# Moving the third weight part of the one-hot build from the Vector engine to the Scalar engine, with a smaller index table and new handshakes

A Trainium2 kernel in raw Bass, reviewed for correctness before it was run.

## The reference

~~~python
import numpy as np
import jax
import jax.numpy as jnp
def _softmax(x, axis=-1):
    return jax.nn.softmax(x, axis=axis)
def _gelu(x):
    return jax.nn.gelu(x, approximate=True)
def _silu(x):
    return jax.nn.silu(x)
def _sigmoid(x):
    return jax.nn.sigmoid(x)
def _layernorm(x, axis=-1, eps=1e-05):
    m = jnp.mean(x, axis=axis, keepdims=True)
    v = jnp.var(x, axis=axis, keepdims=True)
    return (x - m) / jnp.sqrt(v + eps)
def _scatter_add(tgt, idx, src, axis=0):
    return tgt.at[idx].add(src)
def _segment_sum(src, seg, n):
    return jax.ops.segment_sum(src, seg, n)
kernel_name = 'mk_gnn_preln_d2_gnn_r8_89a80f'
def setup_inputs(seed: int=0):
    np.random.seed(seed)
    _w = jnp.asarray
    def _rec_inputs():
        import jax
        import jax.numpy as jnp
        _gk = jax.random.key(seed)
        x = -0.0005121 + 1.001 * jax.random.normal(jax.random.fold_in(_gk, 1), (6250, 64), jnp.float32)
        _s = jax.random.randint(jax.random.fold_in(_gk, 2), (100000,), 0, 6250, jnp.int32)
        _d = jax.random.randint(jax.random.fold_in(_gk, 3), (100000,), 0, 6250, jnp.int32)
        _loop = jnp.arange(6250, dtype=jnp.int32)
        src = jnp.concatenate([_s, _d, _loop])
        dst = jnp.concatenate([_d, _s, _loop])
        _o = jnp.argsort(dst, stable=True)
        src = src[_o]
        dst = dst[_o]
        edge_attr_64 = 0.000189758 + 1.00013 * jax.random.normal(jax.random.fold_in(_gk, 11), (206250, 64), jnp.float32)
        edge_weight = jax.random.uniform(jax.random.fold_in(_gk, 13), (206250,), jnp.float32, 0.0, 0.999998)
        return (x, src, dst, edge_attr_64, edge_weight)
    x, src, dst, edge_attr_64, edge_weight = _rec_inputs()
    def _L0_gnn_setup():
        import jax, jax.numpy as jnp
        import numpy as np
        N, E = (6250, 100000)
        NODE_D, EDGE_D, HID = (64, 64, 64)
        key = jax.random.key(seed)
        ks = jax.random.split(key, 12)
        node_features = jax.random.normal(ks[0], (N, NODE_D), dtype=jnp.float32)
        edge_index = jax.random.randint(ks[1], (2, E), 0, N, dtype=jnp.int64)
        edge_features = jax.random.normal(ks[2], (E, EDGE_D), dtype=jnp.float32)
        s = 0.05
        W1 = jax.random.normal(ks[3], (NODE_D + EDGE_D, HID), dtype=jnp.float32) * s
        b1 = jax.random.normal(ks[4], (HID,), dtype=jnp.float32) * s
        W2 = jax.random.normal(ks[5], (HID, HID), dtype=jnp.float32) * s
        b2 = jax.random.normal(ks[6], (HID,), dtype=jnp.float32) * s
        U1 = jax.random.normal(ks[7], (NODE_D + HID, HID), dtype=jnp.float32) * s
        c1 = jax.random.normal(ks[8], (HID,), dtype=jnp.float32) * s
        U2 = jax.random.normal(ks[9], (HID, NODE_D), dtype=jnp.float32) * s
        c2 = jax.random.normal(ks[10], (NODE_D,), dtype=jnp.float32) * s
        return {'node_features': node_features, 'edge_index': edge_index, 'edge_features': edge_features, 'W1': W1, 'b1': b1, 'W2': W2, 'b2': b2, 'U1': U1, 'c1': c1, 'U2': U2, 'c2': c2}
    _L0_gnn_all = _L0_gnn_setup()
    _L0_gnn_in = {k: v for k, v in _L0_gnn_all.items() if k in ('W1', 'b1', 'W2', 'b2', 'U1', 'c1', 'U2', 'c2')}
    del _L0_gnn_all
    def _L1_gnn_setup():
        import jax, jax.numpy as jnp
        import numpy as np
        N_NODES = 6250
        N_EDGES = 100000
        D_FEAT = 64
        key = jax.random.key(seed)
        k1, k2, k3 = jax.random.split(key, 3)
        x = jax.random.normal(k1, (N_NODES, D_FEAT), dtype=jnp.float32)
        eidx = jax.random.randint(k2, (2, N_EDGES), 0, N_NODES, dtype=jnp.int64)
        enorm = jax.random.uniform(k3, (N_EDGES,), dtype=jnp.float32)
        return {'x': x, 'eidx': eidx, 'enorm': enorm}
    _L1_gnn_all = _L1_gnn_setup()
    _L1_gnn_in = {k: v for k, v in _L1_gnn_all.items() if k in ()}
    del _L1_gnn_all
    return {'x': x, 'src': src, 'dst': dst, 'edge_attr_64': edge_attr_64, 'edge_weight': edge_weight, 'L0_gnn_W1': _L0_gnn_in['W1'], 'L0_gnn_b1': _L0_gnn_in['b1'], 'L0_gnn_W2': _L0_gnn_in['W2'], 'L0_gnn_b2': _L0_gnn_in['b2'], 'L0_gnn_U1': _L0_gnn_in['U1'], 'L0_gnn_c1': _L0_gnn_in['c1'], 'L0_gnn_U2': _L0_gnn_in['U2'], 'L0_gnn_c2': _L0_gnn_in['c2']}
def reference(x, src, dst, edge_attr_64, edge_weight, L0_gnn_W1, L0_gnn_b1, L0_gnn_W2, L0_gnn_b2, L0_gnn_U1, L0_gnn_c1, L0_gnn_U2, L0_gnn_c2):
    import jax
    import jax.numpy as jnp
    def _L0_gnn_ref(node_features, edge_index, edge_features, W1, b1, W2, b2, U1, c1, U2, c2):
        import jax, jax.numpy as jnp
        import numpy as np
        N, E = (6250, 100000)
        NODE_D, EDGE_D, HID = (64, 64, 64)
        src = edge_index[0]
        dst = edge_index[1]
        src_features = node_features[src]
        msg_input = jnp.concatenate([src_features, edge_features], axis=-1)
        h = jax.nn.relu(msg_input @ W1 + b1)
        messages = h @ W2 + b2
        aggregated = jax.ops.segment_sum(messages, dst, num_segments=node_features.shape[0])
        update_input = jnp.concatenate([node_features, aggregated], axis=-1)
        g = jax.nn.relu(update_input @ U1 + c1)
        new_node_features = g @ U2 + c2
        return new_node_features
    def _L1_gnn_ref(x, eidx, enorm):
        import jax, jax.numpy as jnp
        import numpy as np
        N_NODES = 6250
        N_EDGES = 100000
        D_FEAT = 64
        sidx, tidx = (eidx[0], eidx[1])
        message = x[sidx] * enorm[:, None]
        res = jax.ops.segment_sum(message, tidx, num_segments=x.shape[0])
        return res
    edge_index = jnp.stack([src, dst])
    h = jnp.maximum(_layernorm(x, axis=-1), 0.0)
    x = x + _L0_gnn_ref(h, edge_index, edge_attr_64, L0_gnn_W1, L0_gnn_b1, L0_gnn_W2, L0_gnn_b2, L0_gnn_U1, L0_gnn_c1, L0_gnn_U2, L0_gnn_c2)
    h = jnp.maximum(_layernorm(x, axis=-1), 0.0)
    x = x + _L1_gnn_ref(h, edge_index, edge_weight)
    return x
_drawn_inputs = setup_inputs
def setup_inputs(seed=0):
    import zlib
    import numpy as np
    out = dict(_drawn_inputs(seed))
    spreads = {}
    factors = {'edge_attr_64': 3.034, 'L0_gnn_c1': 4.032, 'L0_gnn_b1': 2.75}
    for name, (base, spread) in spreads.items():
        noise = np.random.default_rng([zlib.crc32(name.encode()), seed]).standard_normal(out[name].shape)
        drawn = base * np.exp(spread * noise) if base else spread * noise
        out[name] = jnp.asarray(drawn.astype(out[name].dtype))
    for name, factor in factors.items():
        out[name] = (out[name] * factor).astype(out[name].dtype)
    return out
~~~

## The kernel before

This version passed the check below.

Parts that the change does not touch are left out, as marked.

~~~python
from contextlib import ExitStack
import concourse.bass as bass
from concourse import mybir
ALU = mybir.AluOpType
ACT = mybir.ActivationFunctionType
F32 = mybir.dt.float32
I32 = mybir.dt.int32
BF16 = mybir.dt.bfloat16
F16 = mybir.dt.float16
AX_X = mybir.AxisListType.X
ds = bass.ds
P = 128
D = 64
T = 8
GE = P * T
W = 40
RING = 3
TWO = 2
NP = 125
BLK = 5
CN = NP * BLK
BC = BLK * D
WT = 6
PARTS = 3
DEG = 96
FAR = -20000.0
ROUND = 12582912.0
SLACK = 31.0
WB = 144
STAGE = 4
QUAD = 4
LATE = 2
BACK = 4
SPLIT = 3
PIECES = 10
SLOTS = 4
ALONE = 6
def steps(eng, count, unroll, body):
# ... lines 39 to 41 left out
    with eng.Fori(1, count // unroll) as turn:
        for slot in range(unroll):
            body(turn * unroll + slot, slot)
def piped(eng, count, unroll, stages, between=None, alone=None):
    assert count % unroll == 0
    longest = max(lag for lag, _ in stages)
# ... lines 48 to 89 left out
def build(nc, x, src, dst, edge_attr, edge_weight, w1, b1, w2, b2, u1, c1, u2, c2, out):
    N = x.shape[0]
    E = src.shape[0]
    NB = N // NP
    CHUNKS = NB // BLK
    FULL = E // GE
    GROUPS = FULL + 1
    OVERLAP = FULL * GE - (E - GE)
    HALF = (GROUPS // 2 + 1, GROUPS // 2 - 1)
    BATCHES = GROUPS // 2
    TILES = GROUPS * T
    COLS = 2 * T * WT
    GC = T * WT
    ROW = NB * GC
    KEYS = NB * WT
    PARAMETERS = 9
    BADS = 2 * T + 6
    WINDOWS = -(-N // W)
# ... lines 108 to 110 left out
    SUMMED = [min(GROUPS, -int(-(CN * (c + 1) + SLACK) // per_group) + 1) for c in range(CHUNKS)]
    READY = [SUMMED[c] + 6 for c in range(CHUNKS)]
    QUADS = GROUPS // QUAD
    GAP = 4
# ... lines 115 to 118 left out
    LATE_AT, LATE_STEP, LATE_FRONT = {}, [], []
    late_of = [[] for _ in range(QUADS)]
    for s in range(GROUPS):
# ... lines 122 to 124 left out
        while waiting and len(LATE_AT[s]) < 2:
# ... lines 126 to 130 left out
            assert not late_of[q] or LATE_STEP[late_of[q][-1]] + 3 <= s
            LATE_FRONT.append(late_of[q][-1] if late_of[q] else None)
            late_of[q].append(n)
            LATE_STEP.append(s)
            LATE_AT[s].append((n, c, q))
    LATE_QUAD = [q for s in range(GROUPS) for _, _, q in LATE_AT[s]]
# ... lines 137 to 146 left out
    FIRST_PIECE = [sum(len(pieces(i)) for i in range(b)) for b in range(BATCHES + 1)]
    STEP = int(per_group)
    def window(b):
        return 2 * STEP * (b - 1)
    SHIFT = WB - 2 * STEP
    LAST_BATCH = [max(b for b in range(BATCHES) if b == 0 or window(b) < CN * (c + 1)) for c in range(CHUNKS)]
    assert all(window(b) + WB <= N + W for b in range(BATCHES))
    table1 = nc.dram_tensor("table1", (N, D), F32, kind="Internal").ap()
    table2 = nc.dram_tensor("table2", (N, D), F32, kind="Internal").ap()
    adjacency = nc.dram_tensor("adjacency", (GROUPS, P, ROW), F32, kind="Internal").ap()
    partial = nc.dram_tensor("partial", (P, BATCHES * COLS), F32, kind="Internal").ap()
    QCOLS = QUAD * GC
    CW = BLK * GC
    assert all(multiplied(b) > 0 for b in range(BATCHES))
    with ExitStack() as ctx:
        def sb(name, shape, dt=F32):
            return ctx.enter_context(nc.sbuf_tensor(name, shape, dt))
        def psum(name, shape):
            return ctx.enter_context(nc.psum_tensor(name, shape, F32))
        def sem(name):
            return ctx.enter_context(nc.semaphore(name))
# ... lines 168 to 200 left out
        t_bad = sb("t_bad", [P, 2, T])
        base = sb("base", [P, 2])
        least = sb("least", [P, 2])
        lowest = sb("lowest", [P, 2])
# ... lines 205 to 209 left out
        fast_i = sb("fast_i", [P, 1], I32)
        base_row = sb("base_row", [1, GROUPS], I32)
        t_cols = sb("t_cols", [P, 2, P])
        col_off = sb("col_off", [P, 2, GC])
        node_off = sb("node_off", [P, BATCHES])
        idx = sb("idx", [P, GROUPS, T], I32)
        rel = sb("rel", [P, GROUPS, T])
        key = sb("key", [P, GROUPS, T], F16)
        lo = sb("lo", [P, GROUPS, T], F16)
        part = [sb(f"part{k}", [P, GROUPS, T], BF16) for k in range(PARTS)]
        rings = sb("rings", [P, 3 * TWO * T * D + TWO * T * (D + 1)])
        eaT = rings[:, 0:TWO * T * D].rearrange("p (s a e) -> p s a e", s=TWO, e=P)
        pre = rings[:, TWO * T * D:2 * TWO * T * D].rearrange("p (s t f) -> p s t f", s=TWO, f=D)
        lo_g = rings[:, 0:2 * GE].rearrange("g (h e) -> g h e", h=2)
        ea_ring = rings[:, 2 * TWO * T * D:3 * TWO * T * D].rearrange("p (s f) -> p s f", s=TWO)
        hid = rings[:, 3 * TWO * T * D:].rearrange("p (s t f) -> p s t f", s=TWO, f=D + 1)
        rows = sb("rows", [P, RING, T, D])
        hot = sb("hot", [P, TWO, T, W])
        h_stage = hot[0:NP, :, :, :].rearrange("p s t w -> p (s t w)").rearrange("p (s f) -> p s f", s=2)
        hot_sum = sb("hot_sum", [P, TWO, W])
        key_now = sb("key_now", [P, T])
        QW = 2 * P
        KW = 2 * KEYS
        bld = sb("bld", [P, 2 * (QW + PARTS * QW + KW)])
        bld_bf = bld[:, :].bitcast(BF16)
        assert 2 * GROUPS * T <= 2 * (QW + PARTS * QW + KW) and PIECES * 4 * BLK * GC <= STAGE * ROW
        def quad(at, n):
            return bld_bf[:, 2 * at:2 * at + 4 * n].rearrange("p (e t) -> p e t", t=4)
        hot_eq = [quad(s * QW, P) for s in range(2)]
        hot_w = [[quad(2 * QW + s * (PARTS * QW + KW) + k * QW, P) for k in range(PARTS)] for s in range(2)]
        hot_key = [bld_bf[:, 2 * at:2 * at + 4 * KEYS].rearrange("p (t c) -> p t c", t=4)
                   for at in (2 * QW + PARTS * QW, 2 * QW + 2 * PARTS * QW + KW)]
        wgt = bld[:, 0:GROUPS * T].rearrange("p (g t) -> p g t", t=T)
        w_left = bld[:, GROUPS * T:2 * GROUPS * T].rearrange("p (g t) -> p g t", t=T)
        s_back = bld[:, 0:SLOTS * COLS].rearrange("p (s c) -> p s c", s=SLOTS)
        u_side = bld[:, 512:512 + 2 * P].rearrange("p (s c) -> p s c", s=2)
        u_turn = bld[:, 768:768 + 2 * D].rearrange("p (s f) -> p s f", s=2)
        place_hot = bld[:, 896:896 + 4 * WB].rearrange("p (s c) -> p s c", s=2)
        iota_key = sb("iota_key", [P, KEYS], F16)
        iota_lo = sb("iota_lo", [P, P, 4], F16)
        assert STAGE * ROW + 2 * COLS + 2 * QCOLS <= 10 * GE
        s_stage = stage[:, STAGE * ROW:STAGE * ROW + 2 * COLS].rearrange("p (s c) -> p s c", s=2)
        late_piece = sb("late_piece", [P, LATE, QUAD * CW])
        late_own = sb("late_own", [P, 2, QCOLS])
        late_sum = [late_own[:, 0, :], late_own[:, 1, :]] + [
            stage[:, STAGE * ROW + 2 * COLS + i * QCOLS:STAGE * ROW + 2 * COLS + (i + 1) * QCOLS] for i in range(2)]
        assert len(late_sum) == BACK
        ident = sb("ident", [P, P])
        ones = sb("ones", [P, P])
        iota = sb("iota", [P, 2 * WB])
        eps = sb("eps", [P, 1])
        w1a = sb("w1a", [D + 1, D])
        w1b2 = sb("w1b2", [P, P])
        w2b = sb("w2b", [D + 1, D])
        w2bT = sb("w2bT", [D, D + 1])
        w2u = sb("w2u", [D + 1, D])
        w2u_twice = sb("w2u_twice", [P, D])
        b2_cols = sb("b2_cols", [D, D])
        u1_deg = sb("u1_deg", [DEG + 1, D])
        u1a = u1_deg[0:D + 1, :]
# ... lines 270 to 340 left out
        ln_rstd = sem("ln_rstd")
        h_staged = sem("h_staged")
        h_turned = sem("h_turned")
        hT_staged = sem("hT_staged")
        t1_made = sem("t1_made")
        t1_staged = sem("t1_staged")
        t1_stored = [sem(f"t1_stored{s}") for s in range(2)]
        gathered = [sem(f"gathered{s}") for s in range(RING)]
        ea_loaded = [sem(f"ea_loaded{s}") for s in range(TWO)]
        ea_turned = sem("ea_turned")
        eaT_kept = sem("eaT_kept")
        q_made = sem("q_made")
        pre_made = sem("pre_made")
        hid_made = sem("hid_made")
        hot_made = sem("hot_made")
        hot_summed = sem("hot_summed")
        acc_added = sem("acc_added")
        group_done = sem("group_done")
        eq_made = sem("eq_made")
        quad_made = sem("quad_made")
        tile_built = sem("tile_built")
        tile_kept = sem("tile_kept")
        adj_stored = [sem(f"adj_stored{s}") for s in range(STAGE)]
        direct_done = sem("direct_done")
        direct_kept = sem("direct_kept")
        late_loaded = [sem(f"late_loaded{s}") for s in range(LATE)]
        late_back = [sem(f"late_back{s}") for s in range(BACK)]
        late_stored = [sem(f"late_stored{s}") for s in range(BACK)]
        late_done = sem("late_done")
        late_kept = sem("late_kept")
        s_stored = [sem(f"s_stored{s}") for s in range(2)]
        g_made = sem("g_made")
        g_staged = sem("g_staged")
        up_made = sem("up_made")
        x1_made = sem("x1_made")
        h2_staged = sem("h2_staged")
        acc2_cleared = sem("acc2_cleared")
        pads_cleared = sem("pads_cleared")
        piece_loaded = [sem(f"piece_loaded{s}") for s in range(PIECES)]
        s_loaded = [sem(f"s_loaded{s}") for s in range(SLOTS)]
        piece_used = sem("piece_used")
# ... lines 382 to 420 left out
        def back_loads(n):
            return sum(LATE_FRONT[i] is not None or ready_for(2 * LATE_QUAD[i]) > 0
                       for i in range(n % BACK, n + 1, BACK))
        def half_of(bank, i):
# ... lines 425 to 437 left out
        def _(sp):
# ... lines 439 to 461 left out
            def load_late(n, c, q, fresh):
# ... lines 463 to 469 left out
                front = LATE_FRONT[n]
                if front is not None:
                    sp.wait_ge(late_stored[front % BACK], 16 * (front // BACK + 1))
                elif ready_for(2 * q):
                    for b in (2 * q, 2 * q + 1):
                        i = direct_upto(b)
                        sp.wait_ge(s_stored[i % 2], 16 * ((i + 1) // 2))
                if front is not None or ready_for(2 * q):
                    if n >= BACK:
                        sp.wait_ge(late_stored[n % BACK], 16 * (n // BACK))
# ... lines 480 to 550 left out
        def _(pool):
# ... lines 552 to 556 left out
            pool.wait_ge(pool_step, 3)
            pool.affine_select(out=ident[:, :], in_=ident[:, :], compare_op=ALU.not_equal, fill=1.0, base=0,
                               pattern=[[-1, P]], channel_multiplier=1).then_inc(consts_set, 1)
            pool.iota(iota[:, :], [[1, 2 * WB]], base=0, channel_multiplier=0,
                      allow_small_or_imprecise_dtypes=True).then_inc(consts_set, 1)
            pool.memset(bad[:, :], 0.0).then_inc(consts_set, 1)
# ... lines 563 to 572 left out
            for t in (t_base, t_max, t_min):
                pool.memset(t[:, :, :], 0.0).then_inc(consts_set, 1)
            pool.memset(base[:, :], 0.0).then_inc(consts_set, 1)
            pool.iota(least[:, :], [[HALF[0], 2]], base=-1, channel_multiplier=1,
                      allow_small_or_imprecise_dtypes=True).then_inc(consts_set, 1)
            pool.iota(lowest[:, :], [[STEP * HALF[0], 2]], base=-2 * STEP, channel_multiplier=STEP,
                      allow_small_or_imprecise_dtypes=True).then_inc(lowest_set, 1)
            pool.memset(t_cols[:, :, :], FAR).then_inc(consts_set, 1)
            pool.iota(col_off[:, :, :], [[STEP, 2], [0, T], [1, WT]], base=0, channel_multiplier=0,
                      allow_small_or_imprecise_dtypes=True).then_inc(consts_set, 1)
            pool.wait_ge(lowest_set, 1)
            pool.memset(lowest[0:1, 0:1], float(N + W - WB)).then_inc(lowest_set, 1)
            pool.wait_ge(consts_set, 13)
            pool.memset(nodes[D:DEG + 1, 0:N], 0.0).then_inc(pool_step, 1)
            pool.wait_ge(pool_step, 4)
            pool.memset(hT[D:D + 1, :], 1.0).then_inc(ones_set, 1)
            pool.wait_ge(ones_set, 1)
            pool.memset(sums1[:, :], 0.0).then_inc(consts_set, 1)
            pool.memset(hid[:, :, :, D:D + 1], 1.0).then_inc(consts_set, 1)
            pool.iota(iota_key[:, :], [[1, KEYS]], base=0, channel_multiplier=0,
                      allow_small_or_imprecise_dtypes=True).then_inc(iotas_set, 1)
            pool.iota(iota_lo[:, :, :], [[1, P], [0, 4]], base=0, channel_multiplier=0,
                      allow_small_or_imprecise_dtypes=True).then_inc(iotas_set, 1)
            pool.wait_ge(src_loaded, 80)
            for h in range(2):
                n = HALF[h]
                pool.tensor_copy(src_f[0:n, h, :], src_i[0:n, h, :]).then_inc(src_made, 1)
            for h in range(2):
                n = HALF[h]
                pool.wait_ge(src_made, h + 1)
                pool.tensor_scalar(hi_g[0:n, h, :], src_f[0:n, h, :], (NP - 1) / 2.0, 1.0 / NP, ALU.subtract,
                                   ALU.mult).then_inc(hi_made, 1)
            for h in range(2):
                n = HALF[h]
                pool.wait_ge(hi_made, h + 1)
                pool.tensor_scalar(hi_g[0:n, h, :], hi_g[0:n, h, :], ROUND, None, ALU.add).then_inc(hi_made, 1)
            for h in range(2):
                n = HALF[h]
                pool.wait_ge(hi_made, h + 3)
                pool.tensor_scalar(hi_g[0:n, h, :], hi_g[0:n, h, :], -ROUND, None, ALU.add).then_inc(hi_made, 1)
            def gather(table, g, slot):
                for t in range(T):
                    pool.indirect_dma_start(
                        out=rows[:, slot, t, :], out_offset=None, in_=table,
                        in_offset=bass.IndirectOffsetOnAxis(ap=idx[:, g, t:t + 1], axis=0),
                    ).then_inc(gathered[slot], 16)
# ... lines 619 to 645 left out
        def _(act):
# ... lines 647 to 651 left out
            def root(n):
                def body(c, slot):
                    wait_step(act, ln_var, c + (n - 1) * CHUNKS)
                    act.activation(of_chunk(std, c), of_chunk(var, c), ACT.Sqrt, bias=eps[0:NP, :],
                                   scale=1.0 / D).then_inc(ln_std, 1)
                return body
            load_groups(act, src_i, src, src_loaded)
# ... lines 659 to 662 left out
            def stage_hT(c, slot):
                wait_step(act, h_turned, c)
                act.copy(hT[0:D, ds(c * CN, CN)].rearrange("f (b n) -> f b n", n=NP),
                         wide(slot)[:, :, 0:NP]).then_inc(hT_staged, 1)
            def stage_t1(c, slot):
                wait_step(act, t1_made, c)
                act.copy(chunked(row_all, c), tall(slot)).then_inc(t1_staged, 1)
            def keep(j, to):
                h, q = j // 2 % 2, j % 2
                g0, n = first_of(h), HALF[h]
                act.wait_ge(table_turned, j + 1)
                act.copy(to[:, g0:g0 + n, 4 * q:4 * q + 4],
                         pair[3][:, j % 2, :].rearrange("p (t g) -> p g t", g=P)[:, 0:n, :]).then_inc(kept_act, 1)
            def keep_sources():
# ... lines 677 to 679 left out
            for j in range(4, 8):
                keep(j, lo)
            for j in range(8, 12):
                keep(j, wgt)
            act.wait_ge(base_turned, 2)
            for h in range(2):
                last = act.copy(base_row[:, first_of(h):first_of(h) + HALF[h]],
                                pair[3][0:1, 1, h * P:h * P + HALF[h]])
            last.then_inc(base_made, 1)
            for h in range(2):
                b0, n = first_of(h) // 2, HALF[h] // 2
                act.wait_ge(cols_turned, h + 1)
                turned = pair[2][:, h, 0:HALF[h]].rearrange("c (b o) -> c b o", o=2)
                for o in range(2):
                    last = act.copy(node_off[o * D:(o + 1) * D, b0:b0 + n], turned[o * D:(o + 1) * D, :, o])
            last.then_inc(cols_kept, 1)
            def keep_eaT(g, slot, bank):
                wait_step(act, ea_turned, g)
                wait_step(act, q_made, g - TWO)
                act.copy(eaT[:, slot, :, :].rearrange("p a e -> p (a e)"), bank).then_inc(eaT_kept, 1)
            def make_hid(g, slot):
                wait_step(act, pre_made, g)
                wait_step(act, group_done, g - TWO)
                act.activation(hid[:, slot, :, 0:D], pre[:, slot, :, :], ACT.Relu).then_inc(hid_made, 1)
            def keep_tile(g, t):
                i = g * T + t
                if t == 0 and g >= STAGE:
                    act.wait_ge(adj_stored[g % STAGE], 16 * (g // STAGE))
                    wait_count(act, direct_done, direct_upto((g - STAGE) // 2))
                act.wait_ge(tile_built, i + 1)
                act.copy(tiles[:, g % STAGE, :, t * WT:(t + 1) * WT],
                         build_bank[i % 3][:, 0:KEYS].rearrange("p (h w) -> p h w", w=WT)).then_inc(tile_kept, 1)
            def keep_partial(b):
                n = direct_upto(b)
                act.wait_ge(direct_done, n)
                if n > 2:
                    act.wait_ge(s_stored[n % 2], 16 * ((n - 1) // 2))
                act.copy(s_stage[:, n % 2, :], u_bank[0]).then_inc(direct_kept, 1)
            def relu_g(c, half):
                cols = (0, SPLIT * NP) if half == 0 else (SPLIT * NP, CN)
                act.wait_ge(g_made, 2 * c + half + 1)
                wait_count(act, up_made, c)
                act.activation(t_stage[0:D, 0, cols[0]:cols[1]], mid_bank[0:D, 0:cols[1] - cols[0]],
                               ACT.Relu).then_inc(g_staged, 1)
            def clear_sums(c):
                last = N + W if c == CHUNKS - 1 else (c + 1) * CN
                act.wait_ge(g_made, 2 * c + 2)
                act.activation(acc2[:, c * CN:last], ones[0:D, 0:1].to_broadcast([D, last - c * CN]), ACT.Copy,
                               scale=0.0).then_inc(acc2_cleared, 1)
            def fast_groups():
                act.wait_ge(table_turned, 20)
                keep_eaT(0, 0, ea_bank)
                keep_eaT(1, 1, ea_bank)
                for s in range(GROUPS + 6):
                    if s < GROUPS:
                        for t in range(3):
                            keep_tile(s, t)
                        make_hid(s, s % TWO)
                        for t in range(3, T):
                            keep_tile(s, t)
                        if s + 2 < GROUPS:
                            keep_eaT(s + 2, s % TWO, ea_bank)
                    if s % 2 == 1 and s >= 3:
                        b = (s - 3) // 2
                        if b < BATCHES and ready_for(b):
                            keep_partial(b)
                    for c in range(CHUNKS):
                        if s == SUMMED[c]:
                            relu_g(c, 0)
                        if s == SUMMED[c] + 1:
                            relu_g(c, 1)
                        if s == SUMMED[c] + 2:
                            clear_sums(c)
                        if s == SUMMED[c] + 3:
                            square(2)(c, 0)
                        if s == SUMMED[c] + 4:
                            root(2)(c, 0)
            def keep_turned(b):
                act.wait_ge(u_turned, b + 1)
                wait_count(act, f_made, b - 1)
                act.copy(u_turn[:, b % 2, :], turn_bank).then_inc(u_turn_kept, 1)
            def fast_end():
                for i in range(BATCHES):
# ... lines 763 to 768 left out
            def stage_a(c, slot):
                wait_step(act, a_turned, c - 2)
                act.copy(t_stage[0:D, slot, :], acc2[:, ds(c * CN, CN)]).then_inc(a_staged, 1)
            def slow_eaT(g, slot):
                keep_eaT(g, slot, pair[slot][:, 0, :])
# ... lines 774 to 778 left out
            with act.Else():
# ... lines 780 to 783 left out
                act.wait_ge(g_made, CHUNKS)
                act.activation(acc2, ones[0:D, 0:1].to_broadcast([D, N + W]), ACT.Copy,
                               scale=0.0).then_inc(acc2_cleared, 1)
                act.wait_ge(turn_made, 2)
                steps(act, CHUNKS, 2, stage_a)
        @block.tensor
        def _(pe):
# ... lines 791 to 850 left out
            for h in range(2):
                pe.transpose(pair[3][0:1, 1, h * P:h * P + HALF[h]], base[0:HALF[h], h:h + 1],
                             ident[0:HALF[h], 0:HALF[h]]).then_inc(base_turned, 1)
            pe.wait_ge(base_made, 1)
# ... lines 855 to 881 left out
            def segment(out, lhs, slot, hot_slot, m):
                for t in range(T):
                    last = pe.matmul(out[0:m, 0:W], lhs[:, slot, t, 0:m], hot[:, hot_slot, t, :],
                                     start=(t == 0), stop=(t == T - 1))
                return last
            def sum_hid(g, slot):
                wait_step(pe, hot_made, g)
                wait_step(pe, hid_made, g)
                wait_step(pe, acc_added, g - 1)
                for t in range(T):
                    pe.matmul(half_of(sum_bank, t)[:, 0:W], hid[:, slot, t, 0:D], hot[:, slot, t, :],
                              start=(t < 2), stop=(t >= T - 2))
                wait_step(pe, hot_summed, g)
                pe.matmul(sum_bank[D:P, W:2 * W], ones[:, 0:D], hot_sum[:, slot, :], start=True,
                          stop=True).then_inc(group_done, 1)
            def build_tile(g, t):
                i = g * T + t
                q, u = i // 4, i % 4
                if u == 0:
                    pe.wait_ge(quad_made, q + 1)
                wait_count(pe, tile_kept, i - 2)
                for k in range(PARTS):
                    last = pe.matmul(build_bank[i % 3][:, 0:KEYS], hot_w[q % 2][k][:, :, u], hot_key[q % 2][:, u, :],
                                     start=(k == 0), stop=(k == PARTS - 1))
                last.then_inc(tile_built, 1)
            def direct(b, half):
                many = ready_for(b) * BLK
                low, high = (0, many // 2) if half == 0 else (many // 2, many)
                if half == 0:
                    pe.wait_ge(tile_kept, (2 * b + 2) * T)
                    pe.wait_ge(h2_staged, ready_for(b))
                    wait_count(pe, direct_kept, direct_upto(b) - 1)
                slot = 2 * b % STAGE
                for h in range(low, high):
                    last = pe.matmul(half_of(u_bank[0], h), h2[:, h * D:(h + 1) * D], tiles[0:NP, slot:slot + 2, h, :],
                                     start=(h < 2), stop=(h >= many - 2))
                if half == 1:
                    last.then_inc(direct_done, 1)
            def late(s):
                for i, (n, c, q) in enumerate(LATE_AT.get(s, [])):
                    if i == 0:
# ... lines 923 to 1081 left out
        def _(dve):
            def centre(n):
                def body(c, slot):
# ... lines 1085 to 1087 left out
                    wait_step(dve, ln_sum, k)
                    dve.tensor_scalar(of_chunk(mean, c), of_chunk(row_sum, c), 1.0 / D, None,
                                      ALU.mult).then_inc(ln_mean, 1)
                    wait_step(dve, ln_mean, k)
# ... lines 1092 to 1110 left out
            def centre_x(c, slot):
                dve.wait_ge(x_loaded[c], 16)
                centre(1)(c, slot)
            unrolled(CHUNKS, ((1, variance(1)), (0, centre_x), (1, stage_h)), 0, lambda: None)
            def tiled(ap):
                return ap.rearrange("g (t e) -> g t e", t=T)
            dve.wait_ge(consts_set, 13)
            dve.wait_ge(dst_loaded, 80)
            for h in range(2):
                n = HALF[h]
                dve.tensor_copy(t_base[0:n, h, :], tiled(dst_i[0:n, h, :])[:, :, 0]).then_inc(t_base_made, 1)
                dve.tensor_copy(base[0:n, h:h + 1], dst_i[0:n, h, 0:1]).then_inc(base_begun, 1)
            for h in range(2):
                n = HALF[h]
# ... lines 1125 to 1133 left out
            for h in range(2):
                dve.tensor_scalar(t_off[:, h, :], t_base[:, h, :], base[:, h:h + 1], None,
                                  ALU.subtract).then_inc(t_off_made, 1)
            dve.wait_ge(lowest_set, 2)
            dve.tensor_tensor(delta[:, :], base[:, :], lowest[:, :], ALU.subtract).then_inc(delta_made, 1)
            dve.tensor_scalar(least[:, :], least[:, :], per_group, SLACK - 1.0, ALU.mult,
                              ALU.subtract).then_inc(least_made, 1)
            dve.wait_ge(t_range_made, 4)
            dve.tensor_scalar(t_bad[:, :, :], t_min[:, :, :], 0.0, None, ALU.is_lt).then_inc(t_bad_made, 1)
            dve.wait_ge(t_off_made, 2)
            dve.tensor_tensor(t_end[:, :, :], t_off[:, :, :], t_max[:, :, :], ALU.add).then_inc(t_off_made, 1)
# ... lines 1145 to 1148 left out
            for h in range(2):
                n = HALF[h]
                dve.tensor_scalar(t_pos[:, h, :], t_off[:, h, :], delta[:, h:h + 1], None,
                                  ALU.add).then_inc(t_pos_made, 1)
                dve.tensor_scalar(bad[0:n, 2 * T + 2 + h:2 * T + 3 + h], delta[0:n, h:h + 1], -0.5, None,
                                  ALU.is_lt).then_inc(bad_made, 1)
                dve.tensor_scalar(bad[0:n, 2 * T + 4 + h:2 * T + 5 + h], delta[0:n, h:h + 1], WB - W + 0.5, None,
                                  ALU.is_gt).then_inc(bad_made, 1)
            for h in range(2):
# ... lines 1158 to 1168 left out
            for h in range(2):
                n = HALF[h]
                dve.tensor_tensor(bad[0:n, 2 * T + h:2 * T + h + 1], base[0:n, h:h + 1], least[0:n, h:h + 1],
                                  ALU.is_lt).then_inc(bad_made, 1)
            dve.wait_ge(t_bad_made, 3)
# ... lines 1174 to 1201 left out
            dve.wait_ge(bad_counted, 1)
            dve.tensor_scalar(fast_f[:, :], bad_all[:, :], 0.5, None, ALU.is_lt).then_inc(fast_made, 1)
            dve.wait_ge(fast_made, 1)
            dve.tensor_copy(fast_i[:, :], fast_f[:, :]).then_inc(fast_made, 1)
            dve.tensor_scalar(base[:, :], base[:, :], fast_f[:, :], None, ALU.mult).then_inc(base_set, 1)
            dve.tensor_tensor(twice[:, :], ident[:, 0:D], ident[:, D:P], ALU.add).then_inc(twice_made, 1)
            dve.wait_ge(base_set, 1)
            for h in range(2):
                n = HALF[h]
                dve.tensor_scalar(rel_g[0:n, h, :], dst_i[0:n, h, :], base[0:n, h:h + 1], None,
                                  ALU.subtract).then_inc(rel_masked if h else rel_made, 1)
                if h == 0:
# ... lines 1214 to 1225 left out
            dve.wait_ge(kept_act, 12)
            dve.tensor_copy(part[0][:, :, :], wgt).then_inc(w_split, 1)
            dve.wait_ge(w_split, 1)
            dve.tensor_tensor(w_left, wgt, part[0][:, :, :], ALU.subtract).then_inc(w_split, 1)
            dve.wait_ge(w_split, 2)
            dve.tensor_copy(part[1][:, :, :], w_left).then_inc(w_split, 1)
            dve.wait_ge(w_split, 3)
            dve.tensor_tensor(w_left, w_left, part[1][:, :, :], ALU.subtract).then_inc(w_split, 1)
            dve.wait_ge(w_split, 4)
            dve.tensor_copy(part[2][:, :, :], w_left).then_inc(w_split, 1)
            dve.wait_ge(base_made, 1)
            dve.wait_ge(kept_dve, 8)
# ... lines 1238 to 1240 left out
            fast = dve.value_load(fast_i[0:1, 0:1], min_val=0, max_val=1)
            iota_bc = iota[:, 0:W].rearrange("p (o w) -> p o w", o=1).to_broadcast([P, T, W])
            def over_window(ap):
                return ap.rearrange("p (t o) -> p t o", o=1).to_broadcast([P, T, W])
            def over(ap, n):
                return ap.rearrange("p (o t) -> p o t", o=1).to_broadcast([P, n, 4])
            def at_group(table, g):
# ... lines 1248 to 1253 left out
                dve.tensor_tensor(pre[:, slot, :, :], rows[:, place % RING, :, :],
                                  bank.rearrange("p (t f) -> p t f", f=D), ALU.add).then_inc(pre_made, 1)
            def make_hot(g):
                wait_step(dve, group_done, g - TWO)
                dve.tensor_tensor(hot[:, g % TWO, :, :], iota_bc, over_window(rel[:, g, :]),
                                  ALU.is_equal).then_inc(hot_made, 1)
            def add_sums(g):
                start = dve.value_load(base_row[0:1, g:g + 1], min_val=0, max_val=N)
                to, count = sums1[:, ds(start, W)], nodes[DEG:DEG + 1, ds(start, W)]
                wait_step(dve, group_done, g)
                wait_step(dve, acc_added, g - 1)
                dve.tensor_tensor(to, to, sum_bank[:, 0:W], ALU.add)
                dve.tensor_tensor(count, count, sum_bank[DEG:DEG + 1, W:2 * W], ALU.add).then_inc(acc_added, 1)
            def sum_hot(g):
                wait_step(dve, hot_made, g)
                dve.tensor_reduce(hot_sum[:, g % TWO, :], hot[:, g % TWO, :, :].rearrange("p t w -> p w t"), AX_X,
                                  ALU.add).then_inc(hot_summed, 1)
            def make_quad(q):
                g, t = q // 2, q % 2 * 4
                wait_count(dve, tile_built, 4 * (q - 1))
                dve.tensor_tensor(hot_eq[q % 2], iota_lo[:, :, :], over(lo[:, g, t:t + 4], P), ALU.is_equal).then_inc(eq_made, 1)
                for u in range(4):
                    dve.tensor_scalar(hot_key[q % 2][:, u, :], iota_key[:, :], key[:, g, t + u:t + u + 1], None,
                                      ALU.is_equal)
                dve.wait_ge(eq_made, q + 1)
                for k in range(PARTS):
                    last = dve.tensor_tensor(hot_w[q % 2][k], hot_eq[q % 2], over(part[k][:, g, t:t + 4], P), ALU.mult)
                last.then_inc(quad_made, 1)
            def add_up(c, up):
                wait_step(dve, up_made, c)
                dve.tensor_tensor(chunked(x_all, c), chunked(x_all, c), up, ALU.add).then_inc(x1_made, 1)
                wait_step(dve, x1_made, c)
            def stage_h2(c, slot):
                normalise(2, c, chunked(row_all, c), h2_staged)
            def keep_late(s):
                products = LATE_AT.get(s, [])
                if products:
                    dve.wait_ge(late_done, products[-1][0] + 1)
                for i, (n, c, q) in enumerate(products):
                    to, of = late_sum[n % BACK], mid_bank[:, i * QCOLS:(i + 1) * QCOLS]
                    if LATE_FRONT[n] is not None or ready_for(2 * q):
                        dve.wait_ge(late_back[n % BACK], 16 * back_loads(n))
                        dve.tensor_tensor(to, of, to, ALU.add).then_inc(late_kept, 1)
                    else:
                        if n >= BACK:
                            dve.wait_ge(late_stored[n % BACK], 16 * (n // BACK))
# ... lines 1300 to 1333 left out
            def place(b):
# ... lines 1335 to 1337 left out
                wait_count(dve, f_made, b - 1)
                dve.tensor_scalar(place_hot[:, b % 2, 0:wide_by], iota[:, 0:wide_by], node_off[:, b:b + 1], None,
                                  ALU.is_equal).then_inc(place_made, 1)
            def put(b):
                dve.wait_ge(f_made, b + 1)
# ... lines 1343 to 1349 left out
            def fast_end():
                dve.wait_ge(tile_built, TILES)
                dve.memset(bld[:, 512:512 + 2 * P], 0.0).then_inc(pads_cleared, 1)
                dve.wait_ge(cols_kept, 1)
                dve.tensor_scalar(node_off[D:P, 0:1], node_off[D:P, 0:1], float(SHIFT), None,
                                  ALU.add).then_inc(off_shifted, 1)
                dve.wait_ge(acc2_cleared, CHUNKS)
# ... lines 1357 to 1368 left out
            def windows(acc, m, g, done, weigh):
# ... lines 1370 to 1372 left out
                with dve.Fori(0, WINDOWS) as k:
                    dve.wait_ge(key_moved, moved0 + k + 1)
                    dve.tensor_tensor(hot[:, 0, :, :], iota_bc, over_window(key_now[:, :]),
                                      ALU.is_equal).then_inc(whot_made, 1)
                    dve.wait_ge(whot_made, n0 + k + 1)
                    if weigh:
                        dve.tensor_tensor(hot[:, 0, :, :], hot[:, 0, :, :], over_window(at_group(wgt, g)),
                                          ALU.mult).then_inc(whot_weighed, 1)
                    dve.tensor_scalar(key_now[:, :], key_now[:, :], -float(W), None,
                                      ALU.add).then_inc(key_moved, 1)
                    dve.wait_ge(wseg_made, n0 + k + 1)
# ... lines 1384 to 1411 left out
_INS = ['x', 'src', 'dst', 'edge_attr_64', 'edge_weight', 'L0_gnn_W1', 'L0_gnn_b1', 'L0_gnn_W2', 'L0_gnn_b2',
        'L0_gnn_U1', 'L0_gnn_c1', 'L0_gnn_U2', 'L0_gnn_c2']
def kernel(**inputs):
# ... lines 1415 to 1420 left out
    for name in _INS:
        a = _np.ascontiguousarray(inputs[name])
        arrays[f"in_{name}_dram"] = a
        args.append(nc.dram_tensor(f"in_{name}_dram", a.shape, _mybir.dt.from_np(a.dtype), kind="ExternalInput").ap())
    shape = _np.asarray(inputs['x']).shape
    args.append(nc.dram_tensor("out_0_dram", shape, _mybir.dt.float32, kind="ExternalOutput").ap())
# ... lines 1427 to 1430 left out
~~~

## The change

The fast path builds adjacency tiles from one-hot matrices weighted by three bf16 parts of each edge weight, and the Vector engine made all three products. The change gives the third product to the Scalar engine as a Copy activation with a per-partition scale. That scale comes from `far_now`, a small fp32 copy of the third part, double-buffered by group. The equality matrix is now made by four `tensor_scalar` operations against a plain `[P, P]` iota, and `far_made` and `far_moved` carry the new handshakes.

~~~diff
--- before.py
+++ after.py
@@ -226,8 +226,9 @@
         rows = sb("rows", [P, RING, T, D])
         hot = sb("hot", [P, TWO, T, W])
         h_stage = hot[0:NP, :, :, :].rearrange("p s t w -> p (s t w)").rearrange("p (s f) -> p s f", s=2)
         hot_sum = sb("hot_sum", [P, TWO, W])
+        far_now = sb("far_now", [P, TWO, T])
         key_now = sb("key_now", [P, T])
         QW = 2 * P
         KW = 2 * KEYS
         bld = sb("bld", [P, 2 * (QW + PARTS * QW + KW)])
@@ -245,9 +246,9 @@
         u_side = bld[:, 512:512 + 2 * P].rearrange("p (s c) -> p s c", s=2)
         u_turn = bld[:, 768:768 + 2 * D].rearrange("p (s f) -> p s f", s=2)
         place_hot = bld[:, 896:896 + 4 * WB].rearrange("p (s c) -> p s c", s=2)
         iota_key = sb("iota_key", [P, KEYS], F16)
-        iota_lo = sb("iota_lo", [P, P, 4], F16)
+        iota_lo = sb("iota_lo", [P, P], F16)
         assert STAGE * ROW + 2 * COLS + 2 * QCOLS <= 10 * GE
         s_stage = stage[:, STAGE * ROW:STAGE * ROW + 2 * COLS].rearrange("p (s c) -> p s c", s=2)
         late_piece = sb("late_piece", [P, LATE, QUAD * CW])
         late_own = sb("late_own", [P, 2, QCOLS])
@@ -357,8 +358,10 @@
         acc_added = sem("acc_added")
         group_done = sem("group_done")
         eq_made = sem("eq_made")
         quad_made = sem("quad_made")
+        far_made = sem("far_made")
+        far_moved = sem("far_moved")
         tile_built = sem("tile_built")
         tile_kept = sem("tile_kept")
         adj_stored = [sem(f"adj_stored{s}") for s in range(STAGE)]
         direct_done = sem("direct_done")
@@ -590,9 +593,9 @@
             pool.memset(sums1[:, :], 0.0).then_inc(consts_set, 1)
             pool.memset(hid[:, :, :, D:D + 1], 1.0).then_inc(consts_set, 1)
             pool.iota(iota_key[:, :], [[1, KEYS]], base=0, channel_multiplier=0,
                       allow_small_or_imprecise_dtypes=True).then_inc(iotas_set, 1)
-            pool.iota(iota_lo[:, :, :], [[1, P], [0, 4]], base=0, channel_multiplier=0,
+            pool.iota(iota_lo[:, :], [[1, P]], base=0, channel_multiplier=0,
                       allow_small_or_imprecise_dtypes=True).then_inc(iotas_set, 1)
             pool.wait_ge(src_loaded, 80)
             for h in range(2):
                 n = HALF[h]
@@ -708,8 +711,19 @@
                     wait_count(act, direct_done, direct_upto((g - STAGE) // 2))
                 act.wait_ge(tile_built, i + 1)
                 act.copy(tiles[:, g % STAGE, :, t * WT:(t + 1) * WT],
                          build_bank[i % 3][:, 0:KEYS].rearrange("p (h w) -> p h w", w=WT)).then_inc(tile_kept, 1)
+            def weigh_last(q):
+                g, t = q // 2, q % 2 * 4
+                if t == 0:
+                    act.copy(far_now[:, g % TWO, :], part[PARTS - 1][:, g, :]).then_inc(far_moved, 1)
+                act.wait_ge(eq_made, q + 1)
+                act.wait_ge(far_moved, g + 1)
+                wait_count(act, tile_built, 4 * (q - 1))
+                for u in range(4):
+                    last = act.activation(hot_w[q % 2][PARTS - 1][:, :, u], hot_eq[q % 2][:, :, u], ACT.Copy,
+                                          scale=far_now[:, g % TWO, t + u:t + u + 1])
+                last.then_inc(far_made, 1)
             def keep_partial(b):
                 n = direct_upto(b)
                 act.wait_ge(direct_done, n)
                 if n > 2:
@@ -728,16 +742,24 @@
                                scale=0.0).then_inc(acc2_cleared, 1)
             def fast_groups():
                 act.wait_ge(table_turned, 20)
                 keep_eaT(0, 0, ea_bank)
+                weigh_last(0)
                 keep_eaT(1, 1, ea_bank)
+                weigh_last(1)
                 for s in range(GROUPS + 6):
                     if s < GROUPS:
                         for t in range(3):
                             keep_tile(s, t)
                         make_hid(s, s % TWO)
-                        for t in range(3, T):
+                        for t in range(3, 5):
                             keep_tile(s, t)
+                        if s + 1 < GROUPS:
+                            weigh_last(2 * s + 2)
+                        for t in range(5, T):
+                            keep_tile(s, t)
+                        if s + 1 < GROUPS:
+                            weigh_last(2 * s + 3)
                         if s + 2 < GROUPS:
                             keep_eaT(s + 2, s % TWO, ea_bank)
                     if s % 2 == 1 and s >= 3:
                         b = (s - 3) // 2
@@ -898,8 +920,9 @@
                 i = g * T + t
                 q, u = i // 4, i % 4
                 if u == 0:
                     pe.wait_ge(quad_made, q + 1)
+                    pe.wait_ge(far_made, q + 1)
                 wait_count(pe, tile_kept, i - 2)
                 for k in range(PARTS):
                     last = pe.matmul(build_bank[i % 3][:, 0:KEYS], hot_w[q % 2][k][:, :, u], hot_key[q % 2][:, u, :],
                                      start=(k == 0), stop=(k == PARTS - 1))
@@ -1270,14 +1293,18 @@
                                   ALU.add).then_inc(hot_summed, 1)
             def make_quad(q):
                 g, t = q // 2, q % 2 * 4
                 wait_count(dve, tile_built, 4 * (q - 1))
-                dve.tensor_tensor(hot_eq[q % 2], iota_lo[:, :, :], over(lo[:, g, t:t + 4], P), ALU.is_equal).then_inc(eq_made, 1)
+                wait_count(dve, far_made, q - 1)
+                for u in range(4):
+                    last = dve.tensor_scalar(hot_eq[q % 2][:, :, u], iota_lo[:, :], lo[:, g, t + u:t + u + 1], None,
+                                             ALU.is_equal)
+                last.then_inc(eq_made, 1)
                 for u in range(4):
                     dve.tensor_scalar(hot_key[q % 2][:, u, :], iota_key[:, :], key[:, g, t + u:t + u + 1], None,
                                       ALU.is_equal)
                 dve.wait_ge(eq_made, q + 1)
-                for k in range(PARTS):
+                for k in range(PARTS - 1):
                     last = dve.tensor_tensor(hot_w[q % 2][k], hot_eq[q % 2], over(part[k][:, g, t:t + 4], P), ALU.mult)
                 last.then_inc(quad_made, 1)
             def add_up(c, up):
                 wait_step(dve, up_made, c)
~~~

## The check

The check is the build for the chip, then a run in the instruction-level simulator with its race detector on. The run must end, and the outputs must be finite and agree with the reference within bounds. The ways it can end:

A. it passes
B. a data race: two accesses to the same memory (SBUF, PSUM or DRAM) that nothing orders, a PSUM bank conflict among them
C. a semaphore race: a wait that different increments can meet, or an increment or clear that is not ordered with a wait and can change what the wait sees
D. deadlock or hang: instructions wait on each other for ever, whether the build finds the cycle, the simulator stops, or the run times out
E. NaN or inf turns up in an output or on the way
F. wrong values: finite, but they differ from the reference by more than the check allows
G. a read of memory that was never written or still holds another tile's data, or an access out of bounds
H. the build refuses the kernel: no space, an operand or instruction that the hardware rules do not allow, or a check of the builder such as low-precision accumulation
I. the chip stops the program with an error

## The review, before the run

**Least trusted: the first read of `part[2]` by the Scalar engine.**
- `weigh_last(0)` opens with `act.copy(far_now[:, g % TWO, :], part[PARTS - 1][:, g, :])`. `act.wait_ge(eq_made, q + 1)` comes only after that copy.
- The Vector engine writes `part[2]` with `dve.tensor_copy(part[2][:, :, :], w_left).then_inc(w_split, 1)`, the fifth `w_split` increment. No Scalar wait on `w_split` is shown, and the change adds none.
- The waits before the copy in `fast_groups` are `table_turned >= 20` and, in `keep_eaT(0, 0, ea_bank)`, `ea_turned`. Both are incremented by TensorE.
- The Vector engine waits for `kept_act` 12 and then runs five passes over 202 × 8 = 1616 columns. Its own `kept_dve` copies appear to precede these passes, so a TensorE wait on `kept_dve` gives no order after `w_split` 5.
- Before this change only the Vector engine read `part`, so TensorE, SP and Scalar had no reason to wait for it.
- Rough timing agrees. The five passes take about 6 to 7 µs after the last table. The Scalar engine has only a few short copies, a branch and one 512-column copy to do.
- The read can therefore precede the write and pick up unwritten bytes. Even if it lands later, nothing orders the two.
- For group 1 onward the copy follows an earlier `eq_made` wait, so only group 0 is exposed.

**`hot_eq` reuse.**
- The Vector engine waits for `far_made` q−1 before rewriting slot q%2, so Scalar's reads of quad q−2 are finished. Safe.
- `s_back` overlays both `hot_eq` slots (columns 0 to 383). Its SP loads are not shown. A wait on `tile_built` would cover Scalar's reads, since TensorE waits for `far_made`; a wait on `quad_made` alone no longer would.

**`hot_w[q % 2][2]`.** Scalar waits for `tile_built` 4(q−1), so the tiles of quad q−2 are done. TensorE waits for `far_made` q+1 as well as `quad_made` q+1. Safe.

**`far_now`.**
- The read as scale follows `act.wait_ge(far_moved, g + 1)`.
- Reuse after two groups is ordered: `keep_tile` waits for tiles that TensorE builds only after the older `far_made`.

**Overlays in `bld`.** Scalar's writes land in old `wgt` and `w_left` columns, but after `eq_made`, which follows the weight split. The final reuse by `place_hot` and `u_side` follows `tile_built` TILES. Safe.

**Counts.**
- `eq_made`, `quad_made` and `far_made` each rise once per quad, 404 in all.
- `far_moved` rises once per group, 202 in all.
- The prologue handles quads 0 and 1, and step s handles 2s+2 and 2s+3 while s+1 < 202.

**Deadlock.**
- Tile 7 of step s needs `tile_kept` 8s+5. Tiles 0 to 4 are kept before `weigh_last(2 * s + 2)`, so all eight tiles can be built.
- Quad 2s+2 needs `tile_built` 8s+4 and quad 2s+3 needs 8s+8; both are reachable.
- The Vector prologue order is hidden. A wait there on group 1 before `make_quad(0)` would form a cycle, so some risk stays.

**Operands.**
- An fp16 pointer scalar with `is_equal` is already used for `hot_key`.
- The strided bf16 outputs are legal SBUF patterns, and the scale is fp32 `[P, 1]`.
- SBUF use falls: `iota_lo` gives back 768 bytes per partition and `far_now` takes 64.

**Numerics.** A 0/1 value times a bf16 value held in fp32 is exact when rounded back to bf16. The product is unchanged.

The Trainium skill page "Trainium Architecture — The Big Picture" says that engines run in parallel and synchronise only through semaphores. Program order on the Vector engine therefore does not protect the Scalar read.

Chances: A 14%, B 60%, C 2%, D 7%, E 5%, F 2%, G 7%, H 2%, I 1%.
Forecast: B.

## The result

The version read memory that it had not written, or went out of bounds.

~~~text
RuntimeError: Attempt to read data for sbuf tensor part2 (id: 42) accessed memory that's uninitialized
~~~

## The repair

A later version passed the same check. Against the failing version:

~~~diff
--- before.py
+++ after.py
@@ -736,18 +736,19 @@
                 act.activation(t_stage[0:D, 0, cols[0]:cols[1]], mid_bank[0:D, 0:cols[1] - cols[0]],
                                ACT.Relu).then_inc(g_staged, 1)
             def clear_sums(c):
                 last = N + W if c == CHUNKS - 1 else (c + 1) * CN
                 act.wait_ge(g_made, 2 * c + 2)
                 act.activation(acc2[:, c * CN:last], ones[0:D, 0:1].to_broadcast([D, last - c * CN]), ACT.Copy,
                                scale=0.0).then_inc(acc2_cleared, 1)
             def fast_groups():
                 act.wait_ge(table_turned, 20)
+                act.wait_ge(w_split, 5)
                 keep_eaT(0, 0, ea_bank)
                 weigh_last(0)
                 keep_eaT(1, 1, ea_bank)
                 weigh_last(1)
                 for s in range(GROUPS + 6):
                     if s < GROUPS:
                         for t in range(3):
                             keep_tile(s, t)
                         make_hid(s, s % TWO)
~~~

## Why

**The fault.** The change gives the Scalar engine its first read of `part[2]`, and nothing printed orders that read after the write.

- The writer is the Vector engine: `dve.tensor_copy(part[2][:, :, :], w_left).then_inc(w_split, 1)`. Counting the printed increments, this is the fifth on `w_split`, after `part[0]`, the first subtraction, `part[1]` and the second subtraction.
- The new reader is the first instruction of `weigh_last(0)`. With q = 0, g and t are both 0, so it runs `act.copy(far_now[:, g % TWO, :], part[PARTS - 1][:, g, :])`. `PARTS` is 3, so this is `part[2]`, allocated under the name `part2` that the tool prints.
- The wait that would tie Scalar to the Vector engine, `act.wait_ge(eq_made, q + 1)`, stands after the copy.
- Before the copy, `fast_groups` has only `act.wait_ge(table_turned, 20)` and the waits inside `keep_eaT(0, 0, ea_bank)`. None of these is a wait on `w_split`.

**Order of events.**
1. The Vector engine starts the split after `dve.wait_ge(kept_act, 12)`, an event that Scalar itself supplies with its `keep` copies.
2. Both engines go on from about the last table, `table_turned` 20. The Vector engine has five passes over 202 × 8 = 1616 columns before `part[2]` is written.
3. Scalar has one 512-column copy.
4. Scalar arrives first. `part[2]` has a tensor of its own, and no other write to it is printed. The simulator therefore finds bytes never written: "Attempt to read data for sbuf tensor part2 (id: 42) accessed memory that's uninitialized".

The same change removes the only other printed reader of `part[2]`: the Vector loop in `make_quad` becomes `for k in range(PARTS - 1):`. Before the change that product ran on the writing engine, later in its program and with other Vector instructions between (a Vector wait on the fifth `w_split` increment is not printed). Moving the product to Scalar lost the cover of the Vector wait `dve.wait_ge(eq_made, q + 1)`, printed right before that product.

**The repair.** It has one line, `act.wait_ge(w_split, 5)`, placed after the wait on `table_turned`.

- It cures the fault and does not merely silence the check. The fifth increment is attached to the instruction that writes `part[2]`, and each earlier pass is itself awaited, so a count of 5 means that the whole tensor is written.
- `part[2]` is written once for all groups, so this single wait also covers every later copy into `far_now`.
- It adds no cycle. In code order, Scalar's printed `keep` calls come before `fast_groups`, and the only printed wait of the Vector engine's passes on Scalar is `kept_act` 12. The version with this line passed the check.
- The line also delays `keep_eaT(0, 0, ea_bank)`, which does not read `part`. A wait placed directly before `weigh_last(0)` should serve as well (not run).

The other lines of the change stayed as they were in the version that passed: the four-step `hot_eq`, the flat `iota_lo`, `far_made`, the order of `weigh_last` among the tiles, and TensorE's extra wait. They have nothing to do with the fault.

**What is not settled.** The message names the tensor, not the instruction or the time. That the reader is group 0's copy follows from the code and from the repair. Whether the race detector would also have reported the pair, had the read come later, is not run.

## On a chip

Yes: the Trainium skill page "Trainium Architecture — The Big Picture" says that engines run in parallel and synchronise only through semaphores, so Scalar could copy whatever bytes `part[2]` held into `far_now`, and the third weight part of group 0's eight tiles could be wrong with no error. This rests on that page and the code; no chip run is shown, and the size of the error would depend on the stale bytes.

## The review in hindsight

The review named the cause exactly but chose another letter: B at 60%, with G at 7%. The step that found the fault was noting that the copy into `far_now` stands before `act.wait_ge(eq_made, q + 1)`, and that no Scalar wait on the fifth `w_split` increment is shown.

The letter went wrong after "Even if it lands later, nothing orders the two.", a sentence that is true of the printed code. The review treated the missing order as the first failure, although its own estimate had already placed the read before the write: five Vector passes of about 6 to 7 µs against a few short Scalar copies.

Two facts in the code then point to G. `part` is allocated by its own `sb(f"part{k}", ...)`, not as a view of `bld`, and the only printed write to `part[2]` is that one `tensor_copy`. A read that comes first therefore meets bytes never written, and the read check objects before any later conflicting write exists. The review wrote that the read can "pick up unwritten bytes" but did not carry this into its chances.

Its other suspicions, the reuse of `hot_eq` under `s_back` and the hidden Vector prologue, did not bear out: the repaired version kept those lines and passed.

## What to carry to other kernels

When an operation moves from one engine to another, list every operand it reads and find, on the new engine, the wait that covers each operand's last write. Operands written once in a prologue need this most, because the old engine's own instruction order and waits covered them, and the new engine inherits neither. (Order on one engine is not a general guarantee either: a Vector instruction that directly follows the writer can read stale data without a semaphore.) Check the first trip separately: a wait placed after the first read protects only later trips. To forecast how such a missing wait shows itself, ask which side arrives first; if the buffer has no earlier writer and the read comes first, expect a read of unwritten memory.
